# Double-buffered context tile in the head attention block, with its load issued earlier in the sequence loop

A Trainium2 kernel in raw Bass, reviewed for correctness before it was run.

## The reference

~~~python
import numpy as np
import jax
import jax.numpy as jnp
def _softmax(x, axis=-1):
    return jax.nn.softmax(x, axis=axis)
def _gelu(x):
    return jax.nn.gelu(x, approximate=True)
def _silu(x):
    return jax.nn.silu(x)
def _sigmoid(x):
    return jax.nn.sigmoid(x)
def _layernorm(x, axis=-1, eps=1e-05):
    m = jnp.mean(x, axis=axis, keepdims=True)
    v = jnp.var(x, axis=axis, keepdims=True)
    return (x - m) / jnp.sqrt(v + eps)
def _scatter_add(tgt, idx, src, axis=0):
    return tgt.at[idx].add(src)
def _segment_sum(src, seg, n):
    return jax.ops.segment_sum(src, seg, n)
kernel_name = 'mk_xattn_ffn_d2_seqx_r4_a936d3'
def setup_inputs(seed: int=0):
    np.random.seed(seed)
    _w = jnp.asarray
    def _rec_inputs():
        import jax
        import jax.numpy as jnp
        _rk = jax.random.key(seed)
        x = -0.0002928 + 1 * jax.random.normal(jax.random.fold_in(_rk, 1), (8, 256, 512), jnp.float32)
        _lenS = 256 - jax.random.randint(jax.random.fold_in(_rk, 7), (8,), 0, max(1, 256 // 4) + 1, jnp.int32)
        _lenS2 = 256 - jax.random.randint(jax.random.fold_in(_rk, 8), (8,), 0, max(1, 256 // 4) + 1, jnp.int32)
        _ctx_2048P = jax.random.normal(jax.random.fold_in(_rk, 11), (8, 16, 512), jnp.float32)
        _ctx_2048c = jax.random.dirichlet(jax.random.fold_in(_rk, 511), 0.3 * jnp.ones((16,), jnp.float32), (8, 256))
        _ctx_2048t = jnp.einsum('bsk,bkd->bsd', _ctx_2048c, _ctx_2048P)
        _ctx_2048t = _ctx_2048t * jax.lax.rsqrt(jnp.mean(jnp.square(_ctx_2048t)) + 1e-12) * 0.953939
        ctx_2048 = -1.39393e-06 + 0.999914 * (_ctx_2048t + 0.3 * jax.random.normal(jax.random.fold_in(_rk, 611), (8, 256, 512), jnp.float32))
        _validS = jnp.arange(256)[None, :] < _lenS[:, None]
        _validS2 = jnp.arange(256)[None, :] < _lenS2[:, None]
        _causal = jnp.tril(jnp.ones((256, 256), dtype=bool))
        mask_Bx1x2048_fk1 = jnp.where(jnp.ones((8, 1, 512), dtype=bool), 1.0, 0.0).astype(jnp.float32)
        mask_BxSx4224_bf0 = jnp.logical_not(jnp.ones((8, 256, 1056), dtype=bool))
        return (x, ctx_2048, mask_Bx1x2048_fk1, mask_BxSx4224_bf0)
    x, ctx_2048, mask_Bx1x2048_fk1, mask_BxSx4224_bf0 = _rec_inputs()
    def _L0_xattn_setup():
        import math
        import jax, jax.numpy as jnp
        import numpy as np
        SIZE = 256
        HEADS = 16
        HEAD_DIM = SIZE // HEADS
        B, T, S = (2, 512, 512)
        NEG = 1000000.0
        key = jax.random.key(seed)
        ks = jax.random.split(key, 10)
        target = jax.random.normal(ks[0], (B, SIZE, T), dtype=jnp.float32)
        source = jax.random.normal(ks[1], (B, SIZE, S), dtype=jnp.float32)
        target_mask = (jax.random.uniform(ks[2], (B, 1, T)) > 0.1).astype(jnp.float32)
        source_mask = (jax.random.uniform(ks[3], (B, 1, S)) > 0.1).astype(jnp.float32)
        scale = 1.0 / math.sqrt(SIZE)
        Wq = jax.random.normal(ks[4], (SIZE, SIZE), dtype=jnp.float32) * scale
        Wk = jax.random.normal(ks[5], (SIZE, SIZE), dtype=jnp.float32) * scale
        Wv = jax.random.normal(ks[6], (SIZE, SIZE), dtype=jnp.float32) * scale
        bq = jax.random.normal(ks[7], (SIZE,), dtype=jnp.float32) * 0.01
        bk = jax.random.normal(ks[8], (SIZE,), dtype=jnp.float32) * 0.01
        bv = jax.random.normal(ks[9], (SIZE,), dtype=jnp.float32) * 0.01
        return {'target': target, 'source': source, 'target_mask': target_mask, 'source_mask': source_mask, 'Wq': Wq, 'bq': bq, 'Wk': Wk, 'bk': bk, 'Wv': Wv, 'bv': bv}
    _L0_xattn_all = _L0_xattn_setup()
    _L0_xattn_in = {k: v for k, v in _L0_xattn_all.items() if k in ('Wq', 'bq', 'Wk', 'bk', 'Wv', 'bv')}
    del _L0_xattn_all
    def _L0_ffn_setup():
        import jax, jax.numpy as jnp
        import numpy as np
        BLOCK_SIZE = 64
        SCALER_BLOCK_SIZE = 64
        NF4 = jnp.array([-1.0, -0.6962, -0.5251, -0.3949, -0.2844, -0.1848, -0.0911, 0.0, 0.0796, 0.1609, 0.2461, 0.3379, 0.4407, 0.5626, 0.723, 1.0], dtype=jnp.bfloat16)
        def nf4_quantize(w):
            flat = w.reshape(-1)
            n_blocks = flat.size // BLOCK_SIZE
            blocks = flat.reshape(n_blocks, BLOCK_SIZE)
            scalers_1 = jnp.max(jnp.abs(blocks), axis=1)
            scaler_mean = scalers_1.mean()
            centered = scalers_1 - scaler_mean
            nsb = n_blocks // SCALER_BLOCK_SIZE
            sb = centered.reshape(nsb, SCALER_BLOCK_SIZE)
            s_absmax = jnp.max(jnp.abs(sb), axis=1, keepdims=True)
            qf = 256.0 / (2.0 * s_absmax)
            q_scalers = jnp.clip(jnp.round(sb * qf), -128, 127).astype(jnp.int8).reshape(-1)
            scaled = (blocks / scalers_1[:, None]).reshape(-1)
            idx = jnp.argmin(jnp.abs(scaled[:, None] - NF4), axis=-1).astype(jnp.uint8)
            packed = idx[::2] << 4 | idx[1::2]
            return (q_scalers, qf[:, 0], scaler_mean, packed)
        def nf4_dequantize(q_scalers, qf, scaler_mean, packed, shape):
            first = NF4[(packed >> 4).astype(jnp.int32)]
            second = NF4[(packed & 15).astype(jnp.int32)]
            nsb = qf.shape[0]
            deq_scalers = (q_scalers.reshape(nsb, SCALER_BLOCK_SIZE) / qf[:, None]).reshape(-1).astype(jnp.bfloat16) + scaler_mean
            rep = jnp.repeat(deq_scalers, BLOCK_SIZE // 2)
            sf = first * rep
            ss = second * rep
            return jnp.stack([sf, ss], axis=-1).reshape(shape)
        def nf4_roundtrip(w):
            return nf4_dequantize(*nf4_quantize(w), w.shape)
        key = jax.random.key(seed)
        k0, k1, k2, k3 = jax.random.split(key, 4)
        d_model, d_ff = (512, 1408)
        x = jax.random.normal(k0, (4, 512, d_model), dtype=jnp.bfloat16)
        weight1 = jax.random.normal(k1, (d_ff, d_model), dtype=jnp.bfloat16) * 0.02
        weight2 = jax.random.normal(k2, (d_ff, d_model), dtype=jnp.bfloat16) * 0.02
        weight3 = jax.random.normal(k3, (d_model, d_ff), dtype=jnp.bfloat16) * 0.02
        return {'x': x, 'weight1': weight1, 'weight2': weight2, 'weight3': weight3}
    _L0_ffn_all = _L0_ffn_setup()
    _L0_ffn_in = {k: v for k, v in _L0_ffn_all.items() if k in ('weight1', 'weight2', 'weight3')}
    del _L0_ffn_all
    def _L1_xattn_setup():
        import jax, jax.numpy as jnp
        import numpy as np
        import math
        DIM = 512
        B, Q_LEN, KV_LEN = (8, 128, 1024)
        key = jax.random.key(seed)
        ks = jax.random.split(key, 8)
        x = jax.random.normal(ks[0], (B, Q_LEN, DIM), dtype=jnp.float32)
        mask = jnp.zeros((B, Q_LEN, KV_LEN + Q_LEN), dtype=bool)
        k_cache = jax.random.normal(ks[1], (B, KV_LEN, DIM), dtype=jnp.float32)
        v_cache = jax.random.normal(ks[2], (B, KV_LEN, DIM), dtype=jnp.float32)
        scale = 1.0 / math.sqrt(DIM)
        wq = jax.random.normal(ks[3], (DIM, DIM), dtype=jnp.float32) * scale
        wk = jax.random.normal(ks[4], (DIM, DIM), dtype=jnp.float32) * scale
        wv = jax.random.normal(ks[5], (DIM, DIM), dtype=jnp.float32) * scale
        wo = jax.random.normal(ks[6], (DIM, DIM), dtype=jnp.float32) * scale
        return {'x': x, 'mask': mask, 'k_cache': k_cache, 'v_cache': v_cache, 'wq': wq, 'wk': wk, 'wv': wv, 'wo': wo}
    _L1_xattn_all = _L1_xattn_setup()
    _L1_xattn_in = {k: v for k, v in _L1_xattn_all.items() if k in ('wq', 'wk', 'wv', 'wo')}
    del _L1_xattn_all
    def _L1_ffn_setup():
        import jax, jax.numpy as jnp
        import numpy as np
        EPS = 1e-08
        def _quantize(w):
            gamma = jnp.mean(jnp.abs(w))
            return jnp.clip(jnp.round(w / (gamma + EPS)), -1.0, 1.0)
        def _bitlinear(x, w):
            return jnp.matmul(x, _quantize(w).T)
        key = jax.random.key(seed)
        k1, k2, k3, k4 = jax.random.split(key, 4)
        d, h = (512, 1408)
        x = jax.random.normal(k1, (4, 512, d), dtype=jnp.float32)
        w1 = jax.random.normal(k2, (h, d), dtype=jnp.float32)
        w2 = jax.random.normal(k3, (h, d), dtype=jnp.float32)
        w3 = jax.random.normal(k4, (d, h), dtype=jnp.float32)
        return {'x': x, 'w1': w1, 'w2': w2, 'w3': w3}
    _L1_ffn_all = _L1_ffn_setup()
    _L1_ffn_in = {k: v for k, v in _L1_ffn_all.items() if k in ('w1', 'w2', 'w3')}
    del _L1_ffn_all
    return {'x': x, 'ctx_2048': ctx_2048, 'mask_Bx1x2048_fk1': mask_Bx1x2048_fk1, 'mask_BxSx4224_bf0': mask_BxSx4224_bf0, 'L0_xattn_Wq': _L0_xattn_in['Wq'], 'L0_xattn_bq': _L0_xattn_in['bq'], 'L0_xattn_Wk': _L0_xattn_in['Wk'], 'L0_xattn_bk': _L0_xattn_in['bk'], 'L0_xattn_Wv': _L0_xattn_in['Wv'], 'L0_xattn_bv': _L0_xattn_in['bv'], 'L0_ffn_weight1': _L0_ffn_in['weight1'], 'L0_ffn_weight2': _L0_ffn_in['weight2'], 'L0_ffn_weight3': _L0_ffn_in['weight3'], 'L1_xattn_wq': _L1_xattn_in['wq'], 'L1_xattn_wk': _L1_xattn_in['wk'], 'L1_xattn_wv': _L1_xattn_in['wv'], 'L1_xattn_wo': _L1_xattn_in['wo'], 'L1_ffn_w1': _L1_ffn_in['w1'], 'L1_ffn_w2': _L1_ffn_in['w2'], 'L1_ffn_w3': _L1_ffn_in['w3']}
def reference(x, ctx_2048, mask_Bx1x2048_fk1, mask_BxSx4224_bf0, L0_xattn_Wq, L0_xattn_bq, L0_xattn_Wk, L0_xattn_bk, L0_xattn_Wv, L0_xattn_bv, L0_ffn_weight1, L0_ffn_weight2, L0_ffn_weight3, L1_xattn_wq, L1_xattn_wk, L1_xattn_wv, L1_xattn_wo, L1_ffn_w1, L1_ffn_w2, L1_ffn_w3):
    import jax
    import jax.numpy as jnp
    def _L0_xattn_ref(target, source, target_mask, source_mask, Wq, bq, Wk, bk, Wv, bv):
        import math
        import jax, jax.numpy as jnp
        import numpy as np
        SIZE = 256
        HEADS = 16
        HEAD_DIM = SIZE // HEADS
        B, T, S = (2, 512, 512)
        NEG = 1000000.0
        b, _, t = target.shape
        s = source.shape[-1]
        q = jnp.einsum('oc,bct->bot', Wq, target) + bq[None, :, None]
        k = jnp.einsum('oc,bcs->bos', Wk, source) + bk[None, :, None]
        v = jnp.einsum('oc,bcs->bos', Wv, source) + bv[None, :, None]
        q = q.reshape(b, HEADS, HEAD_DIM, t)
        k = k.reshape(b, HEADS, HEAD_DIM, s)
        v = v.reshape(b, HEADS, HEAD_DIM, s)
        dot = jnp.einsum('bhdt,bhds->bhts', q, k) / math.sqrt(HEAD_DIM)
        mask = target_mask[:, :, :, None] * source_mask[:, :, None, :]
        dot = mask * dot - (1.0 - mask) * NEG
        amap = jax.nn.softmax(dot, axis=-1) * mask
        out = jnp.einsum('bhts,bhds->bhdt', amap, v)
        return out.reshape(b, HEADS * HEAD_DIM, t)
    def _L0_ffn_ref(x, weight1, weight2, weight3):
        import jax, jax.numpy as jnp
        import numpy as np
        BLOCK_SIZE = 64
        SCALER_BLOCK_SIZE = 64
        NF4 = jnp.array([-1.0, -0.6962, -0.5251, -0.3949, -0.2844, -0.1848, -0.0911, 0.0, 0.0796, 0.1609, 0.2461, 0.3379, 0.4407, 0.5626, 0.723, 1.0], dtype=jnp.bfloat16)
        def nf4_quantize(w):
            flat = w.reshape(-1)
            n_blocks = flat.size // BLOCK_SIZE
            blocks = flat.reshape(n_blocks, BLOCK_SIZE)
            scalers_1 = jnp.max(jnp.abs(blocks), axis=1)
            scaler_mean = scalers_1.mean()
            centered = scalers_1 - scaler_mean
            nsb = n_blocks // SCALER_BLOCK_SIZE
            sb = centered.reshape(nsb, SCALER_BLOCK_SIZE)
            s_absmax = jnp.max(jnp.abs(sb), axis=1, keepdims=True)
            qf = 256.0 / (2.0 * s_absmax)
            q_scalers = jnp.clip(jnp.round(sb * qf), -128, 127).astype(jnp.int8).reshape(-1)
            scaled = (blocks / scalers_1[:, None]).reshape(-1)
            idx = jnp.argmin(jnp.abs(scaled[:, None] - NF4), axis=-1).astype(jnp.uint8)
            packed = idx[::2] << 4 | idx[1::2]
            return (q_scalers, qf[:, 0], scaler_mean, packed)
        def nf4_dequantize(q_scalers, qf, scaler_mean, packed, shape):
            first = NF4[(packed >> 4).astype(jnp.int32)]
            second = NF4[(packed & 15).astype(jnp.int32)]
            nsb = qf.shape[0]
            deq_scalers = (q_scalers.reshape(nsb, SCALER_BLOCK_SIZE) / qf[:, None]).reshape(-1).astype(jnp.bfloat16) + scaler_mean
            rep = jnp.repeat(deq_scalers, BLOCK_SIZE // 2)
            sf = first * rep
            ss = second * rep
            return jnp.stack([sf, ss], axis=-1).reshape(shape)
        def nf4_roundtrip(w):
            return nf4_dequantize(*nf4_quantize(w), w.shape)
        w1 = nf4_roundtrip(weight1)
        w2 = nf4_roundtrip(weight2)
        w3 = nf4_roundtrip(weight3)
        a = jnp.einsum('bsd,fd->bsf', x, w1)
        b = jnp.einsum('bsd,fd->bsf', x, w2)
        h = jax.nn.silu(a) * b
        return jnp.einsum('bsf,df->bsd', h, w3)
    def _L1_xattn_ref(x, mask, k_cache, v_cache, wq, wk, wv, wo):
        import jax, jax.numpy as jnp
        import numpy as np
        import math
        DIM = 512
        B, Q_LEN, KV_LEN = (8, 128, 1024)
        q = jnp.einsum('bsd,ed->bse', x, wq)
        k_new = jnp.einsum('bsd,ed->bse', x, wk)
        v_new = jnp.einsum('bsd,ed->bse', x, wv)
        k = jnp.concatenate([k_cache, k_new], axis=1)
        v = jnp.concatenate([v_cache, v_new], axis=1)
        scale = 1.0 / math.sqrt(q.shape[-1])
        scores = jnp.einsum('bqd,bkd->bqk', q, k) * scale
        attn = jax.nn.softmax(scores, axis=-1)
        out = jnp.einsum('bqk,bkd->bqd', attn, v)
        return jnp.einsum('bqd,ed->bqe', out, wo)
    def _L1_ffn_ref(x, w1, w2, w3):
        import jax, jax.numpy as jnp
        import numpy as np
        EPS = 1e-08
        def _quantize(w):
            gamma = jnp.mean(jnp.abs(w))
            return jnp.clip(jnp.round(w / (gamma + EPS)), -1.0, 1.0)
        def _bitlinear(x, w):
            return jnp.matmul(x, _quantize(w).T)
        x1 = _bitlinear(x, w1)
        x2 = _bitlinear(x, w2)
        hidden = jax.nn.sigmoid(x1) * x2
        return _bitlinear(hidden, w3)
    x = x + _L0_xattn_ref(_layernorm(x, axis=-1), ctx_2048, mask_Bx1x2048_fk1, mask_Bx1x2048_fk1, L0_xattn_Wq, L0_xattn_bq, L0_xattn_Wk, L0_xattn_bk, L0_xattn_Wv, L0_xattn_bv)
    x = x + _L0_ffn_ref(_layernorm(x, axis=-1), L0_ffn_weight1, L0_ffn_weight2, L0_ffn_weight3)
    x = x + _L1_xattn_ref(_layernorm(x, axis=-1), mask_BxSx4224_bf0, ctx_2048, ctx_2048, L1_xattn_wq, L1_xattn_wk, L1_xattn_wv, L1_xattn_wo)
    x = x + _L1_ffn_ref(_layernorm(x, axis=-1), L1_ffn_w1, L1_ffn_w2, L1_ffn_w3)
    return x
_drawn_inputs = setup_inputs
def setup_inputs(seed=0):
    import zlib
    import numpy as np
    out = dict(_drawn_inputs(seed))
    spreads = {}
    factors = {'L0_xattn_bq': 44.053, 'L0_xattn_bk': 64.0, 'L0_xattn_bv': 64.0}
    for name, (base, spread) in spreads.items():
        noise = np.random.default_rng([zlib.crc32(name.encode()), seed]).standard_normal(out[name].shape)
        drawn = base * np.exp(spread * noise) if base else spread * noise
        out[name] = jnp.asarray(drawn.astype(out[name].dtype))
    for name, factor in factors.items():
        out[name] = (out[name] * factor).astype(out[name].dtype)
    return out
~~~

## The kernel before

This version passed the check below.

Parts that the change does not touch are left out, as marked.

~~~python
from contextlib import ExitStack
import concourse.bass as bass
from concourse import mybir
F32 = mybir.dt.float32
BF16 = mybir.dt.bfloat16
FP16 = mybir.dt.float16
ALU = mybir.AluOpType
ACT = mybir.ActivationFunctionType
AX = mybir.AxisListType
P = 128
B = 8
S = 256
D = 512
F = 1408
DK = D // P
SK = S // P
FK = F // P
HEADS = 16
HD = S // HEADS
G = 4
NG = HEADS // G
LN_EPS = 1e-5
NEG = 1.0e6
HALF = 64
MASK_ROW = 3 * HD
MASK_ROWS = 9
MAX_ROW = MASK_ROW + MASK_ROWS
STACK = MAX_ROW + 2
MASK_BY = 2.0 ** 5
MAX_BY = 2.0 ** 15
LEVEL = [-1.0, -0.6953125, -0.5234375, -0.39453125, -0.28515625, -0.1845703125, -0.09130859375, 0.0,
         0.07958984375, 0.1611328125, 0.24609375, 0.337890625, 0.44140625, 0.5625, 0.72265625, 1.0]
FROM = [None, -0.84375, -0.60546875, -0.45703125, -0.337890625, -0.234375, -0.1376953125, -0.04541015625,
        0.0400390625, 0.12060546875, 0.2041015625, 0.29296875, 0.390625, 0.50390625, 0.64453125, 0.86328125]
QB = 64
BLOCKS = F * D // QB
BPP = BLOCKS // P
SP_P = 88
ROUND = 1.5 * 2.0 ** 23
XS = 1024.0
HS = 64.0
# ... lines 42 to 58 left out
def make_tools(nc, ctx):
    def sb(name, shape, dt):
        return ctx.enter_context(nc.sbuf_tensor(name, shape, dt))
    def ps(name, shape, dt=F32):
        return ctx.enter_context(nc.psum_tensor(name, shape, dt))
    def sem(name):
        return ctx.enter_context(nc.semaphore(name))
    return sb, ps, sem
def weights_block(nc, keep, dram, A):
# ... lines 68 to 79 left out
    WIDE = BPP * QB
    UNIT = WIDE // 4
    UB = BPP // 4
    UNITS = 12
    CHUNKS = ((0, 512), (512, 448), (960, 448))
    ON_ACT = (2, 5, 8, 11, 14)
    ON_DVE = tuple(i for i in range(1, 16) if i not in ON_ACT)
    NA, ND = len(ON_ACT), len(ON_DVE)
    RING_A, RING_D = 4, 7
    RISE = [None] + [LEVEL[i] - LEVEL[i - 1] for i in range(1, 16)]
    OFFSET = LEVEL[0] + sum(RISE[i] for i in ON_ACT) / 2
    MIX = [("a", 0), ("a", 1), ("d", 0), ("a", 2), ("d", 1), ("d", 2), ("d", 3), ("a", 3), ("d", 4), ("d", 5),
           ("d", 6), ("a", 4), ("d", 7), ("d", 8), ("d", 9)]
    TAKE_AFTER = (1, 3, 4)
# ... lines 94 to 102 left out
    O = sb("O", [P, DK, S], F32)
    U = sb("U", [P, D], F32)
# ... lines 105 to 109 left out
    dq = over[:, 3 * P:6 * P].rearrange("p (w j) -> p w j", j=P)
    wq = keep["x_early"][:].bitcast(BF16)[:, 0:WIDE]
    diag = keep["x_parts"][:].rearrange("p r k t -> p (r k t)").bitcast(BF16).rearrange("p (l c) -> p l c", c=P)
    edge = sb("level_edge", [P, NA], F32)
# ... lines 114 to 150 left out
    GROUP = [(0, 1), (1, 3)]
    PEAKS = [(0, 0, UB), (0, UB, BPP), (1, 0, BPP // 2), (1, BPP // 2, BPP), (2, 0, BPP // 2), (2, BPP // 2, BPP)]
    PEAKS_AFTER = {0: (2,), 1: (3, 4), 2: (5,)}
# ... lines 154 to 258 left out
    def tensor(pe):
        pe.wait_ge(const_b, 3)
        done = 0
        def side_job(n):
# ... lines 263 to 274 left out
            for e in range(m):
                last = nc.tensor.transpose(pt[:, P * e:P * (e + 1)], wq[:, c0 + P * e:c0 + P * (e + 1)],
                                           keep["identb"][:])
            last.then_inc(turned, 1)
# ... lines 279 to 304 left out
    def vector(dve):
# ... lines 306 to 351 left out
            step(nc.vector.reciprocal(rq[:, two], top[:, two]))
            step(nc.vector.tensor_scalar(qf[:, two], rq[:, two], 128.0, None, ALU.mult))
            step(nc.vector.tensor_tensor(dq6, cen6, qf[:, two].unsqueeze(2).broadcast_to([SP_P, 2 * n, QB]), ALU.mult))
            step(nc.vector.tensor_scalar(qs[:, v0:v1, :], dq[:, v0:v1, :], ROUND, ROUND, ALU.add, ALU.subtract))
            step(nc.vector.tensor_scalar(qs[:, v0:v1, :], qs[:, v0:v1, :], -128.0, 127.0, ALU.max, ALU.min))
            step(nc.vector.tensor_copy(top[:, two], qf[:, two]))
            step(nc.vector.reciprocal(rq[:, two], top[:, two]))
            step(nc.vector.tensor_tensor(dq6, qs6, rq[:, two].unsqueeze(2).broadcast_to([SP_P, 2 * n, QB]), ALU.mult))
            nc.vector.tensor_tensor(rp[:, v0:v1, :], dq[:, v0:v1, :], mean_b, ALU.add).then_inc(rep_done, 1)
        def dequantise(u):
            w, q = u // 4, u % 4
            dve.wait_ge(d_used, ND * (u + 1))
            dve.wait_ge(rep_in[min(w, 1)], 16 if w == 0 else 32)
            if u >= 4:
                dve.wait_ge(turned, turns_to(u - 4))
            a = acc[u % 2]
            by = rep[:, w, UB * q:UB * (q + 1)]
            out = wq[:, UNIT * q:UNIT * (q + 1)]
            nc.vector.scalar_tensor_tensor(out[:, 0:512].rearrange("p (n e) -> p n e", e=QB),
                                           a[:, 0, :].rearrange("p (n e) -> p n e", e=QB), OFFSET,
                                           by[:, 0:8].unsqueeze(2).broadcast_to([P, 8, QB]), ALU.add, ALU.mult)
            nc.vector.scalar_tensor_tensor(out[:, 512:1408].rearrange("p (a n e) -> p a n e", a=2, e=QB),
                                           a[:, 1:3, 0:448].rearrange("p a (n e) -> p a n e", e=QB), OFFSET,
                                           by[:, 8:22].rearrange("p (a n) -> p a n", a=2).unsqueeze(3)
                                           .broadcast_to([P, 2, 7, QB]), ALU.add, ALU.mult).then_inc(unit_dve, 1)
        peaks(0)
        prepare(0)
        peaks(1)
        for u in range(UNITS):
            if u >= 2:
                dequantise(u - 2)
            if u + 1 < UNITS:
                prepare(u + 1)
            if u == 1:
                scalers(0)
            if u == 3:
                scaler_sums(1)
            if u == 4:
                scalers(1)
            steps(u)
            for n in PEAKS_AFTER.get(u, ()):
                peaks(n)
            if u == 0:
                scaler_sums(0)
            yield u
        dequantise(UNITS - 2)
        dequantise(UNITS - 1)
    keep["weights"] = {
        "scope": scope, "sync": sync, "gpsimd": gpsimd, "scalar": scalar, "tensor": tensor, "vector": vector,
        "prob": prob, "O": O, "U": U, "level": acc, "pV": pV, "pM": pM, "turns": len(turns), "turned_act": turned_act, "unit_dve": unit_dve, "units": UNITS,
        "d_used": d_used, "a_used": a_used, "d_steps": ND * UNITS, "a_steps": NA * UNITS, "const_b": const_b, "ones": ones,
    }
WAT = ("k", "v", "q", "o")
def attention_scales_of(keep):
    t = keep["att_scales"]
    return t[:, 0:6], t[:, 6:12], t[:, 12:14], t[:, 14:15], t[:, 15:16]
def early_tiles(keep):
    x = keep["x_early"][:, 0:2 * SK * D].rearrange("p (h k d) -> p h k d", h=2, d=D)
    xn = keep["x_early"][:, 2 * SK * D:3 * SK * D].rearrange("p (k d) -> p k d", d=D)
    return x, xn
def head_attention_block(nc, keep, dram, A):
    W = keep["weights"]
    with ExitStack() as ctx:
        ctx.enter_context(W["scope"])
        sb, ps, sem = make_tools(nc, ctx)
        wq = sb("wq", [P, SK, S], F32)
        wk = sb("wk", [P, SK, S], F32)
        wv = sb("wv", [P, SK, S], F32)
        bq = sb("bq", [P, SK], F32)
        bq4 = sb("bq4", [P, SK], F32)
        bk = sb("bk", [P, SK], F32)
        bv = sb("bv", [P, S], F32)
        halfpow = sb("halfpow", [P, SK], F32)
        pjunk = sb("pjunk", [P, 64], F32)
        vjunk = sb("vjunk", [P, 64], F32)
        start_junk = sb("start_junk", [P, 2], F32)
        inputs = sb("inputs", [P, 2, SK, D], F32)
        xin, cx = inputs[:, 0], inputs[:, 1]
        xres = sb("xres", [P, SK, D], F32)
        tgt = sb("tgt", [P, SK, D], F32)
        st = sb("st", [P, SK, 6], F32)
        mv = sb("mv", [P, SK, 2], F32)
        rstd = sb("rstd", [P, SK], F32)
        mrow = sb("mrow", [P, D], F32)
        mall = sb("mall", [B, D], F32)
        mcol = sb("mcol", [P, DK, B], F32)
        msrc = sb("msrc", [P, DK], F32)
        splits = sb("splits", [P, 6 * D], F32)
        qf = [splits[:, D * i:D * (i + 1)] for i in range(2)]
        qp = [splits[:, D * (2 + i):D * (3 + i)].bitcast(FP16).rearrange("p (r t) -> p r t", r=2) for i in range(2)]
        qb = [splits[:, D * (2 + i):D * (3 + i)].bitcast(BF16).rearrange("p (r t) -> p r t", r=2) for i in range(2)]
        stacks = sb("stacks", [P, 2, NG * D], F32)
        Qs, Ks = (stacks[:, i].bitcast(FP16).rearrange("p (g s t) -> p g s t", g=NG, s=2) for i in range(2))
        Qb, Kb = (stacks[:, i].bitcast(BF16).rearrange("p (g s t) -> p g s t", g=NG, s=2) for i in range(2))
        mrows = sb("mask_rows", [B, 8, D], FP16)
        bks = sb("bks", [P, SK], F32)
        htops = sb("head_tops", [P, 8], F32)
        htop5 = sb("head_top5", [5, 8], F32)
        hbound = sb("head_bound", [P, 8], F32)
        hscale = sb("head_scale", [P, 8], F32)
        prob = W["prob"]
        vst = sb("vst", [P, DK, S], F32)
        vt = sb("vt", [P, 2, DK, G, 32], F32)
        nmx = sb("nmx", [P, 2, 2, 2, DK], F32)
        nmp = sb("nmp", [P, 2, 2, 2, DK], FP16)
        nrow = [sb(f"nrow{i}", [2 * G, D], FP16) for i in range(2)]
        U = W["U"]
        rs = sb("rs", [P, DK, G], F32)
        O = W["O"]
        x2, xn2 = early_tiles(keep)
        xh, xl = keep["x_parts"][:, 0], keep["x_parts"][:, 1]
        hid_scale, ctx_top = keep["hid_scale"], keep["ctx_top"]
        rep_rows = tgt[0:SP_P, 0, 0:P].bitcast(BF16).rearrange("p (w j) -> p w j", w=2)
        one_row = tgt[0:1, 0, P:2 * P]
        ones5 = tgt[0:5, 0, 2 * P:3 * P]
        rep_top = tgt[0:SP_P, 1, 0:2]
        rep_two = tgt[0:1, 1, 2:4]
        hid_one = tgt[0:1, 1, 4:5]
        tops = tgt[:, 1, 8:13]
        top5 = tgt[0:5, 1, 16:17]
        diag5 = tgt[0:5, 1, 24:29]
        bound = tgt[:, 1, 32:37]
        inv = tgt[:, 1, 40:46]
        scale, unscale, kv_scale, s_scale, o_scale = attention_scales_of(keep)
        raw = [inputs[:].rearrange("p a k d -> p (a k d)"), splits[:, 0:4 * D]]
        turned2 = W["level"][0][:, 0:2, :]
        pA = [W["level"][i][:, 0:2, :] for i in range(2)]
        pB = [W["level"][i][:, 2, :] for i in range(2)]
        pV, pM = W["pV"], W["pM"]
        mk, mr = xres[0:B, 0, :], xres[0:B, 1, :]
        flat_stacks = stacks[:].rearrange("p a n -> p (a n)")
        homes = ([flat_stacks[:, SK * D * i:SK * D * (i + 1)] for i in range(4)]
                 + [splits[:, SK * D * i:SK * D * (i + 1)] for i in range(3)] + [vst[:].rearrange("p k d -> p (k d)")])
        names = ("w_in const_ln x_in  cx_in cx_read xr_in xr_read out_done out_store ln_stat ln_var ln_rstd ln_done "
                 "mrow_in mrow_read mall_in mcol_pe mcol_set msrc_set q_pe q_act q_mul q_pool q_store v_pe v_dve vt_ready a_pe max_done "
                 "nm_a nmp_done nm_pe nm_act b_pe exp_done av_pe av_act t_pe t_a t_done o_pe dch plch vt_zero vcopy "
                 "mask_in mask_chain mask_done mask_out rep_in rep_peaked rep_turned rep_read rep_peaked_one scale_chain scale_one scale_all scale_done "
                 "x_turned x_high x_low ctx_in ctx_summed htopped htop_pe htop_read htop_diag hspread hbound_read hs_chain hscaled topped top_pe top_read top_diag top_spread bound_read att_chain ones_set")
        raw_in = [sem(f"raw_in{i}") for i in range(2)]
        s = {n: sem(n) for n in names.split() if n != "out_store"}
        s["out_store"] = keep["out_store"]
        q_out = [sem(f"q_out{i}") for i in range(2)]
        filled = [sem(f"filled{i}") for i in range(NG)]
        maxrow = [sem(f"maxrow{i}") for i in range(NG)]
        x_t = A["x"].rearrange("b (k p) d -> b p k d", p=P)
        c_t = A["ctx"].rearrange("b (k p) d -> b p k d", p=P)
        x1_t = dram["x1"].rearrange("b (k p) d -> b p k d", p=P)
        m_row = A["mask"]
        FILL = 16 * 8
        LNCH = 3
        MISC = {
            (0, 0): [("q", 0, 1), ("k", 0, 1)], (0, 1): [("nm", 1, 0), None], (0, 2): [("t", 3, -1), None],
            (0, 3): [("o", 0, -1), ("o", 1, -1)],
            (1, 0): [("q", 1, 1), ("k", 1, 1)], (1, 1): [("nm", 2, 0), None], (1, 2): [("t", 0, 0), None],
            (2, 1): [("nm", 3, 0), None], (2, 2): [("t", 1, 0), None], (2, 3): [("v", 0, 1), ("v", 1, 1)],
            (3, 1): [("nm", 0, 1), None], (3, 2): [("t", 2, 0), None],
        }
        LAST = {(2, 1): [None, ("rep", 0, 0)], (2, 3): [None, ("one", 0, 0)], (3, 0): [("x", 0, 0), None],
                (3, 1): [("top", 0, 0), None], (3, 3): [("spread", 0, 0), None]}
        FIRST = {3: ("mask", 0, 0), 4: ("htop", 0, 0), 5: ("hspread", 0, 0), 6: ("q", 0, 0), 7: ("k", 0, 0), 8: ("q", 1, 0),
                 9: ("k", 1, 0), 10: ("v", 0, 0), 11: ("v", 1, 0)}
        def emptied(kind, i, n):
            if kind == "mask":
                return s["mcol_set"], 1
            if kind == "htop":
                return s["htop_read"], 1
            if kind == "hspread":
                return s["hbound_read"], 1
            if kind in "qk":
                return s["q_act"], 4 * n + 2 * i + (kind == "k") + 1
            if kind == "v":
                return s["v_dve"], 2 * n + i + 1
            if kind == "t":
                return s["t_done"], 4 * n + i + 1
            if kind == "nm":
                return s["nm_act"], 4 * n + i + 1
            if kind == "rep":
                return s["rep_read"], 1
            if kind == "one":
                return s["scale_done"], 1
            if kind == "top":
                return s["top_read"], 1
            if kind == "spread":
                return s["bound_read"], 1
            return s["out_done"], 2 * n + i + 2
        def present(job, first, last):
            return job is not None and not (job[2] < 0 and first) and not (job[2] > 0 and last)
        def row_units(b, g, c):
            ahead = g + 1 if c == 0 else g + 2
            nb, ng = (b, ahead) if ahead < NG else (b + 1, ahead - NG)
            return nb, ng, 12 if c == 0 else 4 * (c - 1), ahead >= NG
        def row_unit(u):
            j = u % 4 ^ 1
            return j % 2, j // 2, u // 4
        def before(job, b, first, last):
            here = [j for j in steady if present(j, first, last)]
            at = here.index(job)
            if at:
                return here[at - 1], b
            return (PROLOGUE[-1], b) if first else (steady[-1], b - 1)
        block = ctx.enter_context(nc.Block())
        def over_sequences(body):
            for b in range(B):
                body(b, b == 0, b == B - 1, b >= B - 2)
        @block.sync
        def _(sp):
            weights = W["sync"](sp)
            next(weights)
            sp.dma_start(mk, A["mask"].rearrange("b o t -> (b o) t")).then_inc(s["mask_in"], 16)
            sp.dma_start(mall[:], A["mask"].rearrange("b o t -> (b o) t")).then_inc(s["mall_in"], 16)
            next(weights)
            sp.dma_start(xin[:], x_t[0]).then_inc(s["x_in"], 16)
            for t, src in ((wq, "a0wqt"), (wk, "a0wkt"), (wv, "a0wvt")):
                sp.dma_start(t[:], A[src].rearrange("(k p) o -> p k o", p=P)).then_inc(s["w_in"], 16)
            for t, src in ((bq, "a0bq"), (bk, "a0bk")):
                sp.dma_start(t[:], A[src].rearrange("(k p) -> p k", p=P),
                             allow_slow_non_contiguous=True).then_inc(s["w_in"], 16)
            sp.dma_start(bv[:], A["a0bv"].partition_broadcast(P)).then_inc(s["w_in"], 16)
            def load_x(b):
                wait(sp, s["ln_done"], 2 * b)
                sp.dma_start(xin[:], x_t[b]).then_inc(s["x_in"], 16)
            def load_ctx(b):
                wait(sp, s["v_pe"], 2 * b)
                sp.dma_start(cx[:], c_t[b]).then_inc(s["cx_in"], 16)
            def load_mrow(b):
                wait(sp, s["mrow_read"], 4 * b)
                sp.dma_start(mrow[:], m_row[b, 0].partition_broadcast(P)).then_inc(s["mrow_in"], 16)
            def store_parts(b, ot):
                for n, to in enumerate((dram["q"], dram["k"])):
                    sp.wait_ge(s["q_pool"], 4 * b + 2 * ot + n + 1)
                    to = to[b, :, P * ot:P * (ot + 1), :].rearrange("r p t -> p r t")
                    high = to[:, 0:3:2, :] if n else to[:, 0:2, :]
                    sp.dma_start(high, qb[n][:, 0:1, :].broadcast_to([P, 2, D])).then_inc(q_out[n], 16)
                    sp.dma_start(to[:, 2 - n, :], qb[n][:, 1, :]).then_inc(q_out[n], 16)
            def fill(b, g):
                wait(sp, s["b_pe"], 64 * b + 16 * (g + 1) - 64)
                stored = 32 * (2 * b + g // 2 + 1)
                sp.wait_ge(q_out[0], stored)
                sp.wait_ge(q_out[1], stored)
                of = slice(4 * HD * g, 4 * HD * (g + 1))
                for h in range(2):
                    at = HALF * h
                    for to, src in ((Qb, dram["q"]), (Kb, dram["k"])):
                        parts = src[b, :, of, :].rearrange("r (d s h) t -> h r d s t", s=2, h=2)[h]
                        sp.dma_start(to[at:at + MASK_ROW, g, :, :], parts).then_inc(filled[g], 16)
                    rq, rk = dram["rowq"][b], dram["rowk"][b, 0:STACK - MASK_ROW]
                    sp.dma_start(Qb[at + MASK_ROW:at + MAX_ROW, g, :, :],
                                 rq.unsqueeze(1).broadcast_to([MASK_ROWS, 2, D])).then_inc(filled[g], 16)
                    sp.dma_start(Kb[at + MASK_ROW:at + STACK, g, :, :],
                                 rk.unsqueeze(1).broadcast_to([STACK - MASK_ROW, 2, D])).then_inc(filled[g], 16)
            def store_masks():
                rows = mrows[:].bitcast(BF16)
                for to, src, times in ((dram["rowq"][:, 0:3], rows[:, 0:1], 3), (dram["rowq"][:, 3:6], rows[:, 1:2], 3),
                                       (dram["rowq"][:, 6:8], rows[:, 2:3], 2), (dram["rowq"][:, 8:9], rows[:, 3:4], 1),
                                       (dram["rowk"][:, 0:3], rows[:, 1:4], 1), (dram["rowk"][:, 3:6], rows[:, 4:7], 1),
                                       (dram["rowk"][:, 6:8], rows[:, 4:6], 1), (dram["rowk"][:, 8:9], rows[:, 4:5], 1),
                                       (dram["rowk"][:, 9:11], rows[:, 7:8], 2)):
                    if times > 1:
                        src = src.broadcast_to([B, times, D])
                    sp.dma_start(to, src).then_inc(s["mask_out"], 16)
            def load_attention_weights():
                sp.wait_ge(s["v_pe"], 2 * B)
                sp.wait_ge(q_out[0], 64 * B)
                sp.wait_ge(q_out[1], 64 * B)
                for i, n in enumerate(WAT):
                    wait(sp, s["topped"], i - 1)
                    sp.dma_start(raw[i % 2].rearrange("p (k e) -> p k e", e=D),
                                 A[f"a1w{n}t"].rearrange("(k p) e -> p k e", p=P)).then_inc(raw_in[i % 2], 16)
            load_mrow(0)
            load_ctx(0)
            next(weights)
            for lo, hi, home in ((0, 4, flat_stacks), (4, 7, splits[:]), (7, 8, homes[7])):
                sp.dma_start(home.rearrange("p (b k d) -> p b k d", k=SK, d=D),
                             A["ctx"][lo:hi].rearrange("b (k p) d -> p b k d", p=P)).then_inc(s["ctx_in"], 16)
            next(weights)
            load_x(1)
            sp.wait_ge(s["mask_done"], 1)
            store_masks()
            sp.wait_ge(s["mask_out"], 16 * 9)
            for ot in range(2):
                store_parts(0, ot)
                fill(0, 2 * ot)
                fill(0, 2 * ot + 1)
            load_ctx(1)
            load_mrow(1)
            def body(b, first, last, ending):
                if b == 4:
                    sp.wait_ge(s["out_store"], 16 * 3)
                    sp.wait_ge(W["turned_act"], W["turns"])
                    for h in range(2):
                        sp.dma_start(x2[:, h], x1_t[h]).then_inc(keep["x_in"][h], 16)
                if last:
                    sp.wait_ge(s["q_pe"], 4 * B)
                    sp.dma_start(rep_rows, dram["rep"][0:2].rearrange("w (p j) -> p w j", p=SP_P)).then_inc(s["rep_in"], 16)
                if not ending:
                    load_x(b + 2)
                if not last:
                    store_parts(b + 1, 0)
                    fill(b + 1, 0)
                if not first:
                    sp.wait_ge(s["out_done"], 2 * b + 1)
                    sp.dma_start(x1_t[b - 1], xres[:]).then_inc(s["out_store"], 16)
                if not last:
                    store_parts(b + 1, 1)
                    fill(b + 1, 1)
                if not last:
                    fill(b + 1, 2)
                sp.wait_ge(s["out_store"], 16 * (b + 1))
                sp.dma_start(xres[:], x_t[b]).then_inc(s["xr_in"], 16)
                if last:
                    load_attention_weights()
                if not ending:
                    load_mrow(b + 2)
                    load_ctx(b + 2)
                if not last:
                    fill(b + 1, 3)
            over_sequences(body)
            sp.wait_ge(s["out_done"], 2 * B + 1)
            sp.dma_start(x1_t[B - 1], xres[:]).then_inc(s["out_store"], 16)
        @block.tensor
        def _(pe):
            held = []
            def run(kind, i, n):
                if kind == "x":
                    pe.wait_ge(s["max_done"], 32 * B)
                    pe.wait_ge(s["ln_done"], 2 * B + 2)
                    for k in range(DK):
                        for t in range(SK):
                            c = (k % 2) * S + t * P
                            x = nc.tensor.transpose(turned2[:, k // 2, c:c + P], xn2[:, t, P * k:P * (k + 1)], keep["identf"][:])
                    x.then_inc(s["x_turned"], 1)
                    return
                if held:
                    pe.wait_ge(*emptied(*held.pop()))
                held.append((kind, i, n))
                if kind == "mask":
                    pe.wait_ge(s["mall_in"], 16)
                    for tt in range(DK):
                        x = nc.tensor.transpose(pM[:, B * tt:B * (tt + 1)], mall[:, P * tt:P * (tt + 1)],
                                                keep["identf"][0:B, 0:B])
                    x.then_inc(s["mcol_pe"], 1)
                elif kind == "htop":
                    pe.wait_ge(s["htopped"], 5)
                    nc.tensor.matmul(pM[0:5, 0:P], htops[:, 0:5], keep["identf"][:], start=True,
                                     stop=True).then_inc(s["htop_pe"], 1)
                elif kind == "hspread":
                    pe.wait_ge(s["htop_diag"], 1)
                    nc.tensor.matmul(pM[:, 0:5], W["ones"][0:5, :], htop5[:, 1:6], start=True,
                                     stop=True).then_inc(s["hspread"], 1)
                elif kind in "qk":
                    if kind == "q":
                        pe.wait_ge(s["ln_done"], 2 * n + 2)
                    else:
                        pe.wait_ge(s["cx_in"], 16 * (n + 1))
                    w, src = (wq, tgt) if kind == "q" else (wk, cx)
                    for k in range(SK):
                        x = nc.tensor.matmul(pM[:], w[:, k, P * i:P * (i + 1)], src[:, k, :],
                                             start=(k == 0), stop=(k == SK - 1))
                    x.then_inc(s["q_pe"], 1)
                elif kind == "v":
                    for sc in range(2):
                        for k in range(SK):
                            x = nc.tensor.matmul(pM[:, S * sc:S * (sc + 1)],
                                                 cx[:, k, P * (2 * i + sc):P * (2 * i + sc + 1)], wv[:, k, :],
                                                 start=(k == 0), stop=(k == SK - 1))
                    x.then_inc(s["v_pe"], 1)
                elif kind == "t":
                    pe.wait_ge(s["av_act"], 4 * n + i + 1)
                    for tt in range(DK):
                        x = nc.tensor.transpose(pM[:, P * tt:P * (tt + 1)], U[:, P * tt:P * (tt + 1)],
                                                keep["identf"][:])
                    x.then_inc(s["t_pe"], 1)
                elif kind == "nm":
                    pe.wait_ge(s["nmp_done"], 4 * n + i + 1)
                    for tt in range(DK):
                        x = nc.tensor.matmul(pM[0:2 * G, P * tt:P * (tt + 1)], nmp[:, :, :, :, tt], keep["identb"][:],
                                             start=True, stop=True)
                    x.then_inc(s["nm_pe"], 1)
                elif kind == "rep":
                    pe.wait_ge(s["rep_peaked"], 1)
                    for w in range(2):
                        x = nc.tensor.matmul(pM[0:1, P * w:P * w + SP_P], rep_top[:, w:w + 1],
                                             keep["identf"][0:SP_P, 0:SP_P], start=True, stop=True)
                    x.then_inc(s["rep_turned"], 1)
                elif kind == "one":
                    pe.wait_ge(s["rep_peaked_one"], 1)
                    pe.wait_ge(s["scale_one"], 1)
                    nc.tensor.matmul(pM[:, 0:1], one_row, hid_one, start=True, stop=True).then_inc(s["scale_all"], 1)
                elif kind == "top":
                    pe.wait_ge(s["topped"], 5)
                    nc.tensor.matmul(pM[0:5, 0:P], tops, keep["identf"][:], start=True, stop=True).then_inc(s["top_pe"], 1)
                elif kind == "spread":
                    pe.wait_ge(s["ones_set"], 1)
                    pe.wait_ge(s["top_diag"], 1)
                    nc.tensor.matmul(pM[:, 0:5], ones5, diag5, start=True, stop=True).then_inc(s["top_spread"], 1)
                else:
                    pe.wait_ge(s["t_done"], 4 * n + 4)
                    for tt in range(DK):
                        x = nc.tensor.transpose(pM[:, P * tt:P * (tt + 1)], O[:, tt, P * i:P * (i + 1)],
                                                keep["identf"][:])
                    x.then_inc(s["o_pe"], 1)
            def row_scores(b, g, u):
                if u == 0:
                    pe.wait_ge(filled[g], FILL * (b + 1))
                n = 64 * b + 16 * g + u
                if u % 2 == 0:
                    wait(pe, s["max_done"], n // 2 - 1)
                h, half, tt = row_unit(u)
                rows = slice(HALF * h, HALF * h + MAX_ROW)
                nc.tensor.matmul(pA[n // 2 % 2][:, h, :], Qs[rows, g, half, P * tt:P * (tt + 1)], Ks[rows, g, half, :],
                                 start=True, stop=True).then_inc(s["a_pe"], 1)
            def column_scores(b, g, c, j):
                if c == 0 and j == 0:
                    pe.wait_ge(maxrow[g], 32 * (b + 1))
                n = 64 * b + 16 * g + 4 * c + j
                wait(pe, s["exp_done"], n - 1)
                rows = slice(HALF * (j % 2), HALF * (j % 2) + STACK)
                nc.tensor.matmul(pB[n % 2], Ks[rows, g, j // 2, P * c:P * (c + 1)], Qs[rows, g, j // 2, :],
                                 start=True, stop=True).then_inc(s["b_pe"], 1)
            def values(b, g, c):
                pe.wait_ge(s["exp_done"], 64 * b + 16 * g + 4 * c + 4)
                if c == 0:
                    wait(pe, s["av_act"], 4 * b + g)
                    pe.wait_ge(s["vt_ready"], 4 * b + g + 1)
                for j in range(G):
                    x = nc.tensor.matmul(pV[32 * j:32 * (j + 1), :], vt[:, g % 2, c, j, :], prob[:, c, j, :],
                                         start=(c == 0), stop=(c == DK - 1))
                x.then_inc(s["av_pe"], 1)
            for u in W["tensor"](pe):
                if u == 6:
                    pe.wait_ge(s["w_in"], 96)
                if u in FIRST:
                    run(*FIRST[u])
            pe.wait_ge(W["unit_dve"], W["units"])
            for u in range(16):
                row_scores(0, 0, u)
            run("nm", 0, 0)
            for u in range(12):
                row_scores(0, 1, u)
            pe.wait_ge(W["turned_act"], W["turns"])
            def body(b, first, last, ending):
# ... lines 793 to 976 left out
        def _(dve):
            def ln_stats(b):
                dve.wait_ge(s["x_in"], 16 * (b + 1))
                for k in range(SK):
                    nc.vector.bn_stats(st[:, k, :], xin[:, k, :]).then_inc(s["ln_stat"], 1)
                for k in range(SK):
                    dve.wait_ge(s["ln_stat"], 4 * b + k + 1)
# ... lines 984 to 1065 left out
            def ln_apply(b):
                dve.wait_ge(s["ln_rstd"], b + 1)
                wait(dve, s["q_pe"], 4 * b - 1)
                for k in range(SK):
                    nc.vector.tensor_scalar(tgt[:, k, :], xin[:, k, :], mv[:, k, 0:1], rstd[:, k:k + 1],
                                            ALU.subtract, ALU.mult).then_inc(s["ln_done"], 1)
            def head_tops():
                dve.wait_ge(s["w_in"], 96)
                for n, t in enumerate((wq[:].rearrange("p k o -> p (k o)"), wk[:].rearrange("p k o -> p (k o)"), bq[:], bk[:])):
                    nc.vector.tensor_reduce(htops[:, n:n + 1], t, AX.X, ALU.max,
                                            apply_absolute_value=True).then_inc(s["htopped"], 1)
# ... lines 1077 to 1120 left out
            def v_evac(b, i):
                dve.wait_ge(s["v_pe"], 2 * b + i + 1)
                if i == 0:
                    wait(dve, s["vt_ready"], 4 * b)
# ... lines 1125 to 1221 left out
def dense_block(nc, keep, dram, A, out):
    with ExitStack() as ctx:
        ctx.enter_context(keep["early"])
        sb, ps, sem = make_tools(nc, ctx)
        UNIT = FK * D // 4
# ... lines 1227 to 1289 left out
        UPS = [(f, min(2, FK - f)) for f in range(0, FK, 2)]
        def ups(l, h):
            return [("up", l, h, n) for n in range(len(UPS))]
        JOBS = (ups(0, 0) + [("turn", 0, 1, 0), ("down", 0, 0, 0)] + ups(0, 1)
# ... lines 1294 to 1299 left out
        N = len(JOBS)
        assert N % 4 == 0
        ACTS = {"up", "q", "k", "v", "s", "pt", "av", "turn"}
        DVES = ACTS | {"down", "wo"}
# ... lines 1304 to 1307 left out
        A_PER = sum(acts(j) for j in JOBS)
        D_PER = sum(dves(j) for j in JOBS)
# ... lines 1310 to 1331 left out
        CHUNKS = 12
        SUM_AFTER = [3, 4, 5, 6, 8, 9, 10, 11, 12, 13, 14, 16]
        MAKE_BEFORE = [("s", 1, 0, 0), ("k", 1, 1, 0), ("q", 1, 1, 0), ("v", 1, 1, 0), ("s", 1, 1, 0), ("av", 1, 0, 0),
                       ("wo", 1, 0, 0), ("wo", 1, 1, 0), ("up", 2, 0, 0), ("up", 2, 0, 1), ("up", 2, 0, 2), ("up", 2, 0, 3)]
        SPLIT_AFTER = {8: "k", 9: "q", 10: "v", 11: "o"}
        CONTEXT_AFTER = [14, 15, 18, 20]
# ... lines 1338 to 1755 left out
def build(nc, A, out, stop_after=3):
    dram = {
        "peak": nc.dram_tensor("scr_peak", (3, BLOCKS), F32, kind="Internal").ap(),
        "rep": nc.dram_tensor("scr_rep", (3, BLOCKS), BF16, kind="Internal").ap(),
        "rowq": nc.dram_tensor("scr_rowq", (B, MASK_ROWS, D), BF16, kind="Internal").ap(),
        "rowk": nc.dram_tensor("scr_rowk", (B, MASK_ROWS + 3, D), BF16, kind="Internal").ap(),
        "q": nc.dram_tensor("scr_q", (B, 3, S, D), BF16, kind="Internal").ap(),
        "k": nc.dram_tensor("scr_k", (B, 3, S, D), BF16, kind="Internal").ap(),
        "x1": nc.dram_tensor("scr_x1", (B, S, D), F32, kind="Internal").ap(),
# ... lines 1765 to 1777 left out
_INS = {
# ... lines 1779 to 1782 left out
_TURNED = {
# ... lines 1784 to 1787 left out
_HEAD_INNER = ("a0bq", "a0bk", "a0wqt", "a0wkt")
# ... lines 1789 to 1795 left out
def kernel(**inputs):
# ... lines 1797 to 1801 left out
    for name, of in list(_INS.items()) + list(_TURNED.items()):
        a = laid_out(name, np.asarray(inputs[of]))
        arrays[f"in_{name}"] = a
        A[name] = nc.dram_tensor(f"in_{name}", a.shape, mybir.dt.from_np(a.dtype), kind="ExternalInput").ap()
    out = nc.dram_tensor("out_x", (B, S, D), F32, kind="ExternalOutput").ap()
# ... lines 1807 to 1810 left out
~~~

## The change

The head attention block keeps two context tiles instead of one, chosen by the parity of the sequence, so the next context can arrive while the current one still feeds the key and value projections. `load_ctx(b)` now waits only for the value projection of sequence `b - 2`, which last used the same tile. Its call moves from the end of the loop body to the start, so the load has nearly a whole sequence in which to land before the projections need it.

~~~diff
--- before.py
+++ after.py
@@ -425,9 +425,11 @@
         pjunk = sb("pjunk", [P, 64], F32)
         vjunk = sb("vjunk", [P, 64], F32)
         start_junk = sb("start_junk", [P, 2], F32)
         inputs = sb("inputs", [P, 2, SK, D], F32)
-        xin, cx = inputs[:, 0], inputs[:, 1]
+        xin = inputs[:, 0]
+        cx_other = sb("cx_other", [P, SK, D], F32)
+        cx = [inputs[:, 1], cx_other[:]]
         xres = sb("xres", [P, SK, D], F32)
         tgt = sb("tgt", [P, SK, D], F32)
         st = sb("st", [P, SK, 6], F32)
         mv = sb("mv", [P, SK, 2], F32)
@@ -570,10 +572,10 @@
             def load_x(b):
                 wait(sp, s["ln_done"], 2 * b)
                 sp.dma_start(xin[:], x_t[b]).then_inc(s["x_in"], 16)
             def load_ctx(b):
-                wait(sp, s["v_pe"], 2 * b)
-                sp.dma_start(cx[:], c_t[b]).then_inc(s["cx_in"], 16)
+                wait(sp, s["v_pe"], 2 * (b - 1))
+                sp.dma_start(cx[b % 2], c_t[b]).then_inc(s["cx_in"], 16)
             def load_mrow(b):
                 wait(sp, s["mrow_read"], 4 * b)
                 sp.dma_start(mrow[:], m_row[b, 0].partition_broadcast(P)).then_inc(s["mrow_in"], 16)
             def store_parts(b, ot):
@@ -643,8 +645,9 @@
                 if last:
                     sp.wait_ge(s["q_pe"], 4 * B)
                     sp.dma_start(rep_rows, dram["rep"][0:2].rearrange("w (p j) -> p w j", p=SP_P)).then_inc(s["rep_in"], 16)
                 if not ending:
+                    load_ctx(b + 2)
                     load_x(b + 2)
                 if not last:
                     store_parts(b + 1, 0)
                     fill(b + 1, 0)
@@ -661,9 +664,8 @@
                 if last:
                     load_attention_weights()
                 if not ending:
                     load_mrow(b + 2)
-                    load_ctx(b + 2)
                 if not last:
                     fill(b + 1, 3)
             over_sequences(body)
             sp.wait_ge(s["out_done"], 2 * B + 1)
@@ -702,18 +704,18 @@
                     if kind == "q":
                         pe.wait_ge(s["ln_done"], 2 * n + 2)
                     else:
                         pe.wait_ge(s["cx_in"], 16 * (n + 1))
-                    w, src = (wq, tgt) if kind == "q" else (wk, cx)
+                    w, src = (wq, tgt) if kind == "q" else (wk, cx[n % 2])
                     for k in range(SK):
                         x = nc.tensor.matmul(pM[:], w[:, k, P * i:P * (i + 1)], src[:, k, :],
                                              start=(k == 0), stop=(k == SK - 1))
                     x.then_inc(s["q_pe"], 1)
                 elif kind == "v":
                     for sc in range(2):
                         for k in range(SK):
                             x = nc.tensor.matmul(pM[:, S * sc:S * (sc + 1)],
-                                                 cx[:, k, P * (2 * i + sc):P * (2 * i + sc + 1)], wv[:, k, :],
+                                                 cx[n % 2][:, k, P * (2 * i + sc):P * (2 * i + sc + 1)], wv[:, k, :],
                                                  start=(k == 0), stop=(k == SK - 1))
                     x.then_inc(s["v_pe"], 1)
                 elif kind == "t":
                     pe.wait_ge(s["av_act"], 4 * n + i + 1)
~~~

## The check

The check is the build for the chip, then a run in the instruction-level simulator with its race detector on. The run must end, and the outputs must be finite and agree with the reference within bounds. The ways it can end:

A. it passes
B. a data race: two accesses to the same memory (SBUF, PSUM or DRAM) that nothing orders, a PSUM bank conflict among them
C. a semaphore race: a wait that different increments can meet, or an increment or clear that is not ordered with a wait and can change what the wait sees
D. deadlock or hang: instructions wait on each other for ever, whether the build finds the cycle, the simulator stops, or the run times out
E. NaN or inf turns up in an output or on the way
F. wrong values: finite, but they differ from the reference by more than the check allows
G. a read of memory that was never written or still holds another tile's data, or an access out of bounds
H. the build refuses the kernel: no space, an operand or instruction that the hardware rules do not allow, or a check of the builder such as low-precision accumulation
I. the chip stops the program with an error

## The review, before the run

**Reuse of the tiles: safe.** `load_ctx(b)` writes `cx[b % 2]`, last read by the k and v jobs of sequence `b - 2`.
- It waits for `v_pe` to reach `2 * (b - 1)`. Each sequence adds 2, so this means both v jobs of `b - 2` have completed.
- The k jobs of that sequence, at (0,0) and (1,0), precede the v jobs at (2,3) on the in-order PE.
- Loads 0 and 1 are the first writes of their tiles.
- Both visible readers, k and v, now use `cx[n % 2]`.

**`raw[0]` over `inputs`: safe.** `load_attention_weights` still waits for `v_pe` at `2 * B`, so every read of `inputs[:, 1]` is over.

**Deadlock: none found.** At the start of body b, sync waits for `v_pe >= 2(b+1)`.
- For b = 0, `FIRST[10]` and `FIRST[11]` supply it, and they depend on nothing later in sync's stream.
- For b >= 1, sync has just passed `fill(b, 3)`, which waits for `b_pe >= 64b`. That covers every column score of PE body b-1, past the v jobs at (2,3).

**The count on `cx_in`: the doubtful place.** Both tiles share one semaphore. PE's wait is `pe.wait_ge(s["cx_in"], 16 * (n + 1))`.

In the old code load b waited for `v_pe >= 2b`. The v jobs of b-1 follow a k job that had waited for load b-1, so at most one load was ever in flight. The new wait proves only that load b-2 was consumed.

Early trips:
- Load 0 is proven done before load 1. `store_parts(0, 1)` waits on `q_pool`, which needs the k jobs that waited for 16.
- After load 1 sync issues `load_mrow(1)`, enters body 0 and issues load 2 once `v_pe >= 2`. Those two v jobs read load 0, so they say nothing about load 1.
- The first k job for sequence 1 is at (0,0) of body 0 and waits for 32. Loads 1 and 2 can both be outstanding. Load 0 gives 16, and the other 16 may be a mixture such as 10 from load 1 and 6 from load 2.
- Nothing orders load 2 after that wait. It comes before `store_parts(1, 0)`, the first step in sync's body 0 that depends on that k job.

The positions repeat. Load b+2 is issued at the start of body b, while k for sequence b+1, later in PE body b, waits for `16 * (b + 2)`. `fill(b, 3)` proves every column score of PE body b-1 complete.

Both transfers leave the sync queue, but queue order does not close this. The Trainium skill's "DMA: Bandwidth & Descriptors" page says completion is not FIFO per issuing engine. It also says two in-flight DMAs sharing a semaphore can pass the earlier one's wait too soon, and asks for one semaphore per in-flight slot. The rest of this kernel follows that: `raw_in`, `q_out` and `filled` are lists of semaphores.

In practice load b+1 normally has most of a sequence to land, so values would probably be right. A detector that works on ordering should still object to the wait. The cure is one `cx_in` semaphore per parity, waiting for `16 * (n // 2 + 1)`.

**Space.** `cx_other` adds 2 * 512 * 4 = 4 KiB per partition. The block already reuses memory heavily (`homes`, `rep_rows` in `tgt`, weights in `x_early`), so the margin may be small. The weight tiles' allocations are not shown, so a build refusal cannot be excluded.

**Other semaphores.** `x_in`, `mrow_in`, `xr_in`, `q_out` and `filled` keep their gating.

**Shapes and numerics.** `cx_other[:]` matches `inputs[:, 1]` as [P, SK, D] F32, and the arithmetic is unchanged. Parity agrees between writer and readers.

Least trust: the shared `cx_in` with `wait(sp, s["v_pe"], 2 * (b - 1))`.

Chances: A 18%, B 7%, C 62%, D 2%, E 0.5%, F 1%, G 1%, H 8%, I 0.5%.
Forecast: C

## The result

The version failed with a semaphore race.

~~~text
SemaphoreRace: PE (I-1650) waits for semaphore $138 cx_in >= 32, which can be met by SP (I-154) (incremented it to 32) and also by SP (I-158) (incremented it to 48): on hardware the wait may pass after either.
~~~

## The repair

A later version passed the same check. Against the failing version:

~~~diff
--- before.py
+++ after.py
@@ -478,24 +478,25 @@
         raw = [inputs[:].rearrange("p a k d -> p (a k d)"), splits[:, 0:4 * D]]
         turned2 = W["level"][0][:, 0:2, :]
         pA = [W["level"][i][:, 0:2, :] for i in range(2)]
         pB = [W["level"][i][:, 2, :] for i in range(2)]
         pV, pM = W["pV"], W["pM"]
         mk, mr = xres[0:B, 0, :], xres[0:B, 1, :]
         flat_stacks = stacks[:].rearrange("p a n -> p (a n)")
         homes = ([flat_stacks[:, SK * D * i:SK * D * (i + 1)] for i in range(4)]
                  + [splits[:, SK * D * i:SK * D * (i + 1)] for i in range(3)] + [vst[:].rearrange("p k d -> p (k d)")])
-        names = ("w_in const_ln x_in  cx_in cx_read xr_in xr_read out_done out_store ln_stat ln_var ln_rstd ln_done "
+        names = ("w_in const_ln x_in cx_read xr_in xr_read out_done out_store ln_stat ln_var ln_rstd ln_done "
                  "mrow_in mrow_read mall_in mcol_pe mcol_set msrc_set q_pe q_act q_mul q_pool q_store v_pe v_dve vt_ready a_pe max_done "
                  "nm_a nmp_done nm_pe nm_act b_pe exp_done av_pe av_act t_pe t_a t_done o_pe dch plch vt_zero vcopy "
                  "mask_in mask_chain mask_done mask_out rep_in rep_peaked rep_turned rep_read rep_peaked_one scale_chain scale_one scale_all scale_done "
                  "x_turned x_high x_low ctx_in ctx_summed htopped htop_pe htop_read htop_diag hspread hbound_read hs_chain hscaled topped top_pe top_read top_diag top_spread bound_read att_chain ones_set")
         raw_in = [sem(f"raw_in{i}") for i in range(2)]
+        cx_in = [sem(f"cx_in{i}") for i in range(2)]
         s = {n: sem(n) for n in names.split() if n != "out_store"}
         s["out_store"] = keep["out_store"]
         q_out = [sem(f"q_out{i}") for i in range(2)]
         filled = [sem(f"filled{i}") for i in range(NG)]
         maxrow = [sem(f"maxrow{i}") for i in range(NG)]
         x_t = A["x"].rearrange("b (k p) d -> b p k d", p=P)
         c_t = A["ctx"].rearrange("b (k p) d -> b p k d", p=P)
         x1_t = dram["x1"].rearrange("b (k p) d -> b p k d", p=P)
         m_row = A["mask"]
@@ -568,19 +569,19 @@
             for t, src in ((bq, "a0bq"), (bk, "a0bk")):
                 sp.dma_start(t[:], A[src].rearrange("(k p) -> p k", p=P),
                              allow_slow_non_contiguous=True).then_inc(s["w_in"], 16)
             sp.dma_start(bv[:], A["a0bv"].partition_broadcast(P)).then_inc(s["w_in"], 16)
             def load_x(b):
                 wait(sp, s["ln_done"], 2 * b)
                 sp.dma_start(xin[:], x_t[b]).then_inc(s["x_in"], 16)
             def load_ctx(b):
                 wait(sp, s["v_pe"], 2 * (b - 1))
-                sp.dma_start(cx[b % 2], c_t[b]).then_inc(s["cx_in"], 16)
+                sp.dma_start(cx[b % 2], c_t[b]).then_inc(cx_in[b % 2], 16)
             def load_mrow(b):
                 wait(sp, s["mrow_read"], 4 * b)
                 sp.dma_start(mrow[:], m_row[b, 0].partition_broadcast(P)).then_inc(s["mrow_in"], 16)
             def store_parts(b, ot):
                 for n, to in enumerate((dram["q"], dram["k"])):
                     sp.wait_ge(s["q_pool"], 4 * b + 2 * ot + n + 1)
                     to = to[b, :, P * ot:P * (ot + 1), :].rearrange("r p t -> p r t")
                     high = to[:, 0:3:2, :] if n else to[:, 0:2, :]
                     sp.dma_start(high, qb[n][:, 0:1, :].broadcast_to([P, 2, D])).then_inc(q_out[n], 16)
@@ -698,19 +699,19 @@
                                      stop=True).then_inc(s["htop_pe"], 1)
                 elif kind == "hspread":
                     pe.wait_ge(s["htop_diag"], 1)
                     nc.tensor.matmul(pM[:, 0:5], W["ones"][0:5, :], htop5[:, 1:6], start=True,
                                      stop=True).then_inc(s["hspread"], 1)
                 elif kind in "qk":
                     if kind == "q":
                         pe.wait_ge(s["ln_done"], 2 * n + 2)
                     else:
-                        pe.wait_ge(s["cx_in"], 16 * (n + 1))
+                        pe.wait_ge(cx_in[n % 2], 16 * (n // 2 + 1))
                     w, src = (wq, tgt) if kind == "q" else (wk, cx[n % 2])
                     for k in range(SK):
                         x = nc.tensor.matmul(pM[:], w[:, k, P * i:P * (i + 1)], src[:, k, :],
                                              start=(k == 0), stop=(k == SK - 1))
                     x.then_inc(s["q_pe"], 1)
                 elif kind == "v":
                     for sc in range(2):
                         for k in range(SK):
                             x = nc.tensor.matmul(pM[:, S * sc:S * (sc + 1)],
~~~

## Which parts matter

Each of these was run through the same check:

- only the part of the repair at lines 493 to 493 (from `s = {n: sem(n) for n in names.split() if n != "out_store"}`) of the failing version: failed with a semaphore race, as before
- the repair without its part at lines 487 to 487 (from `names = ("w_in const_ln x_in  cx_in cx_read xr_in xr_read out_done out`) of the failing version: passed the check

## Why

**What the change did.** Two edits in `load_ctx` matter together with the move of its call to the start of the loop body. The tile became `cx[b % 2]`, and the guard became `wait(sp, s["v_pe"], 2 * (b - 1))`, where it had been `2 * b`. The completion count stayed on one semaphore, `s["cx_in"]`, and PE still waited with `pe.wait_ge(s["cx_in"], 16 * (n + 1))`.

**The arithmetic of the message.** Only `load_ctx` increments `cx_in`, by 16 per load. Load 0 brings it to 16, load 1 to 32 and load 2 to 48. A wait for 32 solves `16 * (n + 1) = 32`, so it belongs to a k job of sequence 1. There are two of these, `("k", 0, 1)` and `("k", 1, 1)`. The message does not say which one I-1650 belongs to. Its two SP instructions are loads 1 and 2, by the values they reach.

**Why the old order held.** Load 2 used to wait for `v_pe >= 4`, that is, for both v jobs of sequence 1. Those follow the k jobs of sequence 1 on PE. The wait for 32 had therefore passed before the increment to 48 could begin.

**Why the new order does not.** Load 2 now waits for `v_pe >= 2`, which the v jobs of sequence 0 supply. On sync, load 2 is the first step of `body(0)`, ahead of `store_parts(1, 0)`, the first step there that depends on a k job of sequence 1. Nothing places load 2 after the wait for 32. Loads 1 and 2 can be in flight together, and increments from either can lift the count from 16 to 32. That is what the tool reports: "on hardware the wait may pass after either".

In each body that issues it, load `b + 2` is likewise not ordered after the wait for `16 * (b + 2)`. The message names the case of b = 0.

The guard is correct for the tile itself. Load `b` overwrites what sequence `b - 2` read, and `v_pe >= 2 * (b - 1)` proves those reads finished. The fault lies in the count, not in buffer reuse.

**The repair.** Three edits work together:
- the list `cx_in = [sem(f"cx_in{i}") for i in range(2)]`;
- the increment `.then_inc(cx_in[b % 2], 16)`;
- the wait `pe.wait_ge(cx_in[n % 2], 16 * (n // 2 + 1))`.

For n = 1 the wait becomes `cx_in[1] >= 16`, and load 2 no longer touches that semaphore. The next load on it is load 3, which waits for `v_pe >= 4`, after the k jobs of sequence 1. Each semaphore thus has at most one load in flight, and the existing guard orders the next increment after every wait on the last. This is a cure, because the count now identifies the load. The early issue and the second tile are kept.

**What the part runs decide.** Adding only the list failed as before, so declaring the semaphores does nothing until the increment and wait use them. The repair without the edit to `names` passed, so removing `cx_in` there is tidying. Moving only the increment or only the wait was not run. Either would leave PE waiting on a semaphore that load 1 does not feed.

**Not settled.** A later placement of `load_ctx` with the two tiles, the new guard and the shared semaphore was not run. Nor is it shown whether real timing would ever let load 2 fill the count before load 1 lands.

## On a chip

It could do harm: a k matmul may start on a context tile part of whose data has not landed, giving wrong keys with no error raised. This rests on the Trainium skill's "DMA: Bandwidth & Descriptors" page, which reports stale partitions on trn2 when two DMAs in flight shared one semaphore. How often it would happen in this kernel is not shown.

## The review in hindsight

The review named the fault and chose the right letter. The deciding step was to ask what the new guard proves: "The new wait proves only that load b-2 was consumed." It then put numbers on it, with load 2 issued after `v_pe >= 2` while a k job waits for 32, and checked that load 2 precedes `store_parts(1, 0)` on sync. That is the pair of loads and the threshold in the tool's message. Its proposed cure, one semaphore per parity with `16 * (n // 2 + 1)`, is what the later version uses.

One sentence is too broad: "The rest of this kernel follows that". `x_in` is a single semaphore, safe because `load_x` waits for `ln_done` at `2 * b`, which keeps one load in flight. `w_in` is also single, and has several loads in flight, but the PE wait shown is for their total of 96. The sound rule concerns what the wait must tell apart, not whether the semaphore is a list.

The doubt about space for `cx_other` was fair. The repaired version keeps that tile and builds.

## What to carry to other kernels

When a tile is double-buffered and its load is allowed to run one trip earlier, check the completion semaphore as well as the tile. A guard that proves the slot is free may no longer prove that the previous load's wait has passed. For each wait, write down the value it needs and ask whether a load that the value does not count can begin to increment that semaphore before the wait has passed. If it can while a load that the value counts may still be in flight, one cure is to give each in-flight slot its own semaphore, recount the thresholds per slot, and ask the same question of each new wait.
